# A change to a kernel

A Trainium2 kernel in Tile for eight cores. Each change is traced through the code before it is run; then its result is given, and at the end why.

## The inputs

From the reference program:

~~~python
kernel_name = 'mk_sandwich_d1_jaxref_r4_a9d572'
~~~

The reference program's inputs, by name, type and shape, before any split over the cores:

~~~text
L0_attn_x: bfloat16 [4, 512, 512]
L0_attn_W_xproj: bfloat16 [96, 512]
L0_attn_W_dt: bfloat16 [512, 64]
L0_attn_b_dt: bfloat16 [512]
L0_attn_A_log: bfloat16 [512, 16]
L0_attn_D_param: bfloat16 [512]
L0_ffn_router_w: bfloat16 [32, 512]
L0_ffn_e_bias: bfloat16 [32]
L0_ffn_W_gate: bfloat16 [32, 512, 256]
L0_ffn_W_up: bfloat16 [32, 512, 256]
L0_ffn_W_down: bfloat16 [32, 256, 512]
L0_ffn_shared_gate: bfloat16 [512, 512]
L0_ffn_shared_up: bfloat16 [512, 512]
L0_ffn_shared_down: bfloat16 [512, 512]
~~~

## The kernel

This version passes the check below. Lines that stand in the diff are not repeated here, as marked.

~~~python
import contextlib
import ml_dtypes
import numpy as np
from concourse import bass, mybir
from concourse.replica_groups import (
    PhysicalAddress,
    get_dma_mask_from_physical,
    logical_to_physical_core_id,
)
BF = mybir.dt.bfloat16
F32 = mybir.dt.float32
OP = mybir.AluOpType
AF = mybir.ActivationFunctionType
AX = mybir.AxisListType
ALL = ("core_a", "core_b", "hbm")
GROUPS = [list(range(8))]
CAP = 80
def input_shard_spec():
    return {
        "L0_attn_x": (("core_a", "core_b"), None, None),
        "L0_attn_W_dt": ("hbm", None),
        "L0_attn_b_dt": ("hbm",),
        "L0_attn_A_log": ("hbm", None),
        "L0_ffn_W_gate": (ALL, None, None),
        "L0_ffn_W_up": (ALL, None, None),
        "L0_ffn_W_down": (ALL, None, None),
    }
def rank_phys(arm, r):
    return logical_to_physical_core_id(arm.logical - arm.logical % 8 + r, arm.node_id_4)
def peer(arm, r):
    ph = rank_phys(arm, r)
    pa = PhysicalAddress.from_phys(ph, node_id=arm.node_id_4)
    return dict(
        pid=pa.pnc,
        routing_id=pa.rid,
        dma_engine_mask=get_dma_mask_from_physical(arm.pa.phys, ph),
    )
def engines_of(arm, src, dst):
    return bin(get_dma_mask_from_physical(rank_phys(arm, src), rank_phys(arm, dst))).count("1")
def const_bf():
    c = np.zeros((128, 704), np.float32)
    i = np.arange(128)
    c[:, 0:128] = np.eye(128)
    c[:, 128:256] = i[:, None] < i[None, :]
    c[:, 256:384] = 1.0
    c[:, 384:704] = np.repeat(np.arange(80), 4)[None, :]
# ... lines 47 to 54 stand in the diff
    return c
def kernel(tc, ins, outs):
    nc = tc.nc
    POOL = mybir.EngineType.Pool
    x = ins["L0_attn_x"]
    out = outs[0][:].rearrange("b t d -> (b t) d")
    pid_v = nc.vector.partition_id()
    half_v = pid_v % 2
    tile_v = (pid_v // 2) * 4 + half_v
    with contextlib.ExitStack() as st:
        cp = st.enter_context(tc.sbuf_pool(name="const", bufs=1))
        wk = st.enter_context(tc.sbuf_pool(name="work", bufs=2))
        pp = st.enter_context(tc.psum_pool(name="ps", bufs=1))
        dp = st.enter_context(tc.tile_pool(name="dr", bufs=1, space=bass.MemoryType.DRAM))
        est = contextlib.ExitStack()
        ep = est.enter_context(tc.sbuf_pool(name="early", bufs=1))
        def ps(shape, dt=F32, name="g"):
            return pp.tile(shape, dt, tag="g", bufs=6, name=name)
        def yb(shape, name):
            return pp.tile(shape, F32, tag="y", bufs=2, name=name)
        LNEXP, SILU = "natural_log_exp_and_others", "silu_and_others"
        nc.scalar.preload_act_table_set(LNEXP)
        xs = ep.tile([128, 4, 512], BF, name="xs")
        cbt = nc.inline_tensor(const_bf(), name="cbt")
        cft = nc.inline_tensor(const_f32(), name="cft")
        cb = cp.tile([128, 704], BF, name="cb")
        cf = cp.tile([128, 610], F32, name="cf")
        wxp = ep.tile([96, 512], BF, name="wxp")
        wdt = ep.tile([128, 2, 64], BF, name="wdt")
        wdtT = ep.tile([65, 256], BF, name="wdtT")
        alog = ep.tile([128, 2, 16], BF, name="alog")
        dpar = ep.tile([128, 512], BF, name="dpar")
        rw = ep.tile([32, 512], BF, name="rw")
        ebias = cp.tile([128, 32], BF, name="ebias")
        SY = nc.sync
        SY.dma_start(out=xs[:, 0, :], in_=x[0, 0:128, :])
        SY.dma_start(out=xs[:, 1, :], in_=x[0, 128:256, :])
        SY.dma_start(out=wxp[:], in_=ins["L0_attn_W_xproj"][:, :])
        SY.dma_start(out=cb[:], in_=cbt[:])
        SY.dma_start(out=wdt[:], in_=ins["L0_attn_W_dt"][:].rearrange("(b p) r -> p b r", p=128))
        SY.dma_start(out=wdtT[64:65, :], in_=ins["L0_attn_b_dt"][:].unsqueeze(0))
        SY.dma_start(out=alog[:], in_=ins["L0_attn_A_log"][:].rearrange("(b p) n -> p b n", p=128))
        SY.dma_start(out=xs[:, 2, :], in_=x[0, 256:384, :])
        SY.dma_start(out=xs[:, 3, :], in_=x[0, 384:512, :])
        SY.dma_start(out=cf[:], in_=cft[:])
# ... lines 100 to 106 stand in the diff
        def weight_prep():
            pt = ps([128, 4, 96], BF)
            for k in range(4):
                nc.tensor.transpose(pt[:, k, :], wxp[:, k * 128 : (k + 1) * 128], ident[0:96, 0:96])
            nc.vector.tensor_copy(wxpT[:], pt[:])
            pt = ps([64, 2, 128], BF)
            for b in range(2):
                nc.tensor.transpose(pt[:, b, :], wdt[:, b, :], ident)
            nc.vector.tensor_copy(wdtT[0:64, :], pt[:].rearrange("p b d -> p (b d)"))
            nc.scalar.activation(aneg[:], alog[:], AF.Exp)
            nc.gpsimd.tensor_scalar(aneg[:], aneg[:], -1.0, None, OP.mult)
        wxpT = ep.tile([128, 4, 96], BF, name="wxpT")
        aneg = ep.tile([128, 2, 16], F32, name="aneg")
        mv = cp.tile([128, 4, 2], F32, name="mv")
        rs0 = cp.tile([128, 4], F32, name="rs0")
        ln0 = cp.tile([128, 4], F32, name="ln0")
        nm0 = cp.tile([128, 4], F32, name="nm0")
        xn = ep.tile([128, 4, 512], BF, name="xn")
        BC = [ep.tile([128, 2, 16, 256], BF, name=f"BC{s}") for s in range(2)]
        delta = [ep.tile([128, 2, 256], F32, name=f"delta{s}") for s in range(2)]
# ... lines 127 to 147 stand in the diff
            for k in range(4):
                nc.tensor.matmul(xd[:], wxpT[:, k, :], xnT[:, k, :], start=(k == 0), stop=(k == 3))
            bcT = ep.tile([96, 256], BF, name=f"bcT{s}")
            nc.vector.tensor_copy(bcT[64:96, :], xd[64:96, :])
            draw = ep.tile([65, 256], BF, name=f"draw{s}")
            nc.gpsimd.memset(draw[64:65, :], 1.0)
# ... lines 154 to 184 stand in the diff
        rwT = cp.tile([128, 4, 32], BF, name="rwT")
        pt = ps([128, 4, 32], BF)
# ... lines 187 to 229 stand in the diff
                    cnt[0] += 1
                    for i in range(4):
# ... lines 232 to 242 stand in the diff
                    for i in range(4):
# ... lines 244 to 249 stand in the diff
        RA = [cp.tile([128, 8, 64], BF, name=f"RA{j}") for j in range(2)]
        r1 = yD
        x2h = cp.tile([128, 2, 512], BF, name="x2h")
        x2l = cp.tile([128, 2, 512], BF, name="x2l")
        hT = cp.tile([128, 4, 256], BF, name="hT")
        lT = cp.tile([128, 4, 256], BF, name="lT")
        nm1 = cp.tile([128, 2], F32, name="nm1")
        pay = cp.tile([128, 2, 64], BF, name="pay")
        wgt = cp.tile([128, 2, 32], BF, name="wgt")
        def exchange(j, yps):
            ysb = cp.tile([128, 2, 256], BF, name=f"ysb{j}")
            nc.scalar.copy(ysb[:], yps[:])
            with tc.collective(replica_groups=GROUPS, shared_outs=[yc[j][:]], sems=1, alternate_barrier_sems=True, stream="e1") as cc:
                (sm,) = cc.sems
                for arm in tc.SwitchCoreId([POOL], n=256):
                    me = arm.logical % 8
                    hf = me % 2
                    cc.remote_dma(yc[j][:, hf, :], ysb[:, 1 - hf, :], remote_sem=sm, **peer(arm, me ^ 1))
                    cc.remote_dma(yc[j][:, hf, :], ysb[:, hf, :], remote_sem=sm, **peer(arm, me))
                    cc.wait_inc(sm, engines_of(arm, me, me) + engines_of(arm, me ^ 1, me), acquire=[yc[j][:]])
        def front(j, after_logits=None, after_pos=None):
            def t1x(name, w=1, dt=F32):
                return cp.tile([128, w], dt, name=f"{name}{j}")
            mv1, mv2 = t1x("mv1", 2), t1x("mv2", 2)
            rs1, rs2, nm2, lt = t1x("rs1"), t1x("rs2"), t1x("nm2"), t1x("lt")
            nc.vector.tensor_tensor(yD[:, j, :], yD[:, j, :], yc[j][:].rearrange("p a d -> p (a d)"), OP.add)
            bs = wk.tile([128, 6], F32, name="bs")
            nc.vector.bn_stats(bs[:], yD[:, j, :])
            nc.vector.bn_aggr(mv1[:], bs[:])
            rstd_of(rs1[:], mv1[:, 1:2], lt[:])
            nc.vector.scalar_tensor_tensor(r1[:, j, :], yD[:, j, :], rs1[:], xo[:, j, :], OP.mult, OP.add)
            bs = wk.tile([128, 6], F32, name="bs")
            nc.vector.bn_stats(bs[:], r1[:, j, :])
            nc.vector.bn_aggr(mv2[:], bs[:])
            rstd_of(rs2[:], mv2[:, 1:2], lt[:])
            nc.vector.scalar_tensor_tensor(nm2[:], mv2[:, 0:1], -1.0, rs2[:], OP.mult, OP.mult)
            x2f = wk.tile([128, 512], F32, tag="f512", bufs=1, name="x2f")
            nc.vector.tensor_scalar(x2h[:, j, :], r1[:, j, :], rs2[:], nm2[:], OP.mult, OP.add)
            nc.scalar.activation(x2f[:], r1[:, j, :], AF.Identity, bias=nm2[:], scale=rs2[:])
            nc.vector.tensor_tensor(x2l[:, j, :], x2f[:], x2h[:, j, :], OP.subtract)
            nc.vector.scalar_tensor_tensor(nm1[:, j : j + 1], mv1[:, 0:1], -1.0, rs1[:], OP.mult, OP.mult)
            with tc.collective(replica_groups=GROUPS, shared_outs=[XA[j][:]], sems=1, stream="xa") as cc:
                (sm,) = cc.sems
                inc = cc.remote_dma_broadcast_einops(XA[j][:], x2h[:, j, :], remote_sem=sm, repeat="R p f -> S p R f")
                cc.wait_inc(sm, inc, acquire=[XA[j][:]])
            jt = slice(j * 128, (j + 1) * 128)
            for src, dst in ((x2h, hT), (x2l, lT)):
                pt = ps([128, 4, 128], BF)
                for k in range(4):
                    nc.tensor.transpose(pt[:, k, :], src[:, j, k * 128 : (k + 1) * 128], ident)
                nc.scalar.copy(dst[:, :, jt], pt[:])
            lg = ps([128, 32])
            for k in range(4):
                nc.tensor.matmul(lg[:], hT[:, k, jt], rwT[:, k, :], start=(k == 0), stop=False)
            for k in range(4):
                nc.tensor.matmul(lg[:], lT[:, k, jt], rwT[:, k, :], start=False, stop=(k == 3))
            sco, sc = t1x("sco", 32), t1x("sc", 32)
            sco_i = nc.scalar.activation(sco[:], lg[:], AF.Exp, scale=-1.0)
            if after_logits is not None:
                after_logits(sco_i)
            nc.vector.tensor_scalar(sco[:], sco[:], 1.0, None, OP.add)
            nc.vector.reciprocal(sco[:], sco[:])
            nc.vector.tensor_tensor(sc[:], sco[:], ebias[:], OP.add)
            scg = sc[:].rearrange("p (g e) -> p g e", e=4)
            M = cp.tile([128, 8, 2], F32, name=f"M{j}")
            N = cp.tile([128, 8, 2], F32, name=f"N{j}")
            t1, t2, t3 = t1x("t1", 8), t1x("t2", 8), t1x("t3", 8)
            nc.vector.tensor_tensor(M[:], scg[:, :, 0:2], scg[:, :, 2:4], OP.max)
            nc.vector.tensor_tensor(N[:], scg[:, :, 0:2], scg[:, :, 2:4], OP.min)
            nc.vector.tensor_tensor(t1[:], M[:, :, 0], M[:, :, 1], OP.max)
            nc.vector.tensor_tensor(t2[:], M[:, :, 0], M[:, :, 1], OP.min)
            nc.vector.tensor_tensor(t3[:], N[:, :, 0], N[:, :, 1], OP.max)
            nc.vector.tensor_tensor(t2[:], t2[:], t3[:], OP.max)
            nc.vector.tensor_tensor(t1[:], t1[:], t2[:], OP.add)
            g8, e8, msk = t1x("g8", 8), t1x("e8", 8), t1x("msk", 32)
            mk, wun, wsum, big = t1x("mk", 32, BF), t1x("wun", 32), t1x("wsum"), t1x("big", 32)
            nc.vector.max(g8[:], t1[:])
            nc.vector.scalar_tensor_tensor(msk[:].rearrange("p (g e) -> p g e", e=4), t1[:].unsqueeze(2).to_broadcast([128, 8, 4]), g8[:, 2:3], scg, OP.is_ge, OP.mult)
            nc.vector.tensor_tensor(msk[:], msk[:], cf[:, 2:34], OP.add)
            nc.vector.max(e8[:], msk[:])
            nc.vector.tensor_scalar(mk[:], msk[:], e8[:, 3:4], None, OP.is_ge)
            pos = ps([128, 2, 32])
            nc.tensor.matmul(pos[:, 0, :], tri, mk[:], start=True, stop=True)
            nc.tensor.matmul(pos[:, 1, :], ones, mk[:], start=True, stop=True)
            if after_pos is not None:
                after_pos()
            nc.vector.tensor_scalar(big[:], mk[:], -1000.0, 1000.0, OP.mult, OP.add)
            nc.vector.tensor_tensor(pay[:, j, 0:32], pos[:, 0, :], big[:], OP.add)
            nc.vector.tensor_copy(pay[:, j, 32:64], pos[:, 1, :])
            with tc.collective(replica_groups=GROUPS, shared_outs=[RA[j][:]], sems=1, stream="ra") as cc:
                (sm,) = cc.sems
                inc = cc.remote_dma_broadcast_einops(RA[j][:], pay[:, j, :], remote_sem=sm, repeat="R p f -> S p R f")
                cc.wait_inc(sm, inc, acquire=[RA[j][:]])
            nc.vector.scalar_tensor_tensor(wun[:], msk[:], e8[:, 3:4], sco[:], OP.is_ge, OP.mult, accum_out=wsum[:])
            nc.vector.tensor_scalar(wsum[:], wsum[:], 1e-20, None, OP.add)
            nc.vector.reciprocal(wsum[:], wsum[:])
            nc.vector.tensor_scalar(wgt[:, j, :], wun[:], wsum[:], 2.5, OP.mult, OP.mult)
        wg = cp.tile([128, 4, 4, 256], BF, name="wg")
        wu = cp.tile([128, 4, 4, 256], BF, name="wu")
# ... lines 349 to 364 stand in the diff
        yps0 = scan(0)
# ... lines 366 to 394 stand in the diff
        for j in range(2):
            nc.vector.tensor_copy(totw[:, :, :, j, :], RA[j][:, :, bass.ds(pid_v * 4 + 32, 4)].rearrange("p (b h) e -> p e b h", h=2))
        totwf = totw[:].rearrange("p e b j h -> p (e b j h)")
        nc.vector.tensor_tensor_scan(pin[:].rearrange("p e t -> p (e t)"), cf[:, 34:98], totwf, 0.0, OP.mult, OP.add)
        nc.vector.tensor_tensor(pin[:].rearrange("p e t -> p (e t)"), pin[:].rearrange("p e t -> p (e t)"), totwf, OP.subtract)
        pg = cp.tile([128, 2, 4, 2, 4], BF, name="pg")
        S = lp.tile([128, 2, 8, CAP, 4], BF, name="S")
        pinv = pin[:].rearrange("p e (b j h) -> p j b h e", j=2, h=2)
        for j in range(2):
# ... lines 404 to 466 stand in the diff
                for ib in range(2):
                    for k in range(4):
# ... lines 469 to 498 stand in the diff
            lt3 = cp.tile([128, 1], F32, name=f"lt3{j}")
            fin = cp.tile([128, 512], BF, name=f"fin{j}")
            bs = wk.tile([128, 6], F32, name="bs")
            nc.vector.bn_stats(bs[:], po[j][:])
            nc.vector.bn_aggr(mv3[:], bs[:])
            rstd_of(rs3[:], mv3[:, 1:2], lt3[:])
            nc.vector.scalar_tensor_tensor(nm3[:], mv3[:, 0:1], -1.0, rs3[:], OP.mult, OP.mult)
            nc.vector.tensor_tensor(nm3[:], nm3[:], nm1[:, j : j + 1], OP.add)
            ff = wk.tile([128, 512], F32, tag="f512", bufs=1, name="ff")
            for q in range(2):
                qs = slice(q * 256, (q + 1) * 256)
                nc.scalar.activation(ff[:, qs], po[j][:, qs], AF.Identity, bias=nm3[:], scale=rs3[:])
                nc.vector.tensor_tensor(fin[:, qs], ff[:, qs], r1[:, j, qs], OP.add)
            with tc.collective(replica_groups=GROUPS, shared_outs=[XA[j][:]], sems=2, alternate_barrier_sems=True, stream=f"gt{j}") as cc:
                for arm in tc.SwitchCoreId([POOL], n=256):
                    me = arm.logical % 8
                    if me == 0:
                        cc.wait_entry_barrier(synchronizes=[XA[j][:]])
                        cc.wait_inc(cc.sems[0], sum(engines_of(arm, r, 0) for r in range(1, 4)), acquire=[XA[j][:, 1:4, :]])
                        cc.wait_inc(cc.sems[1], sum(engines_of(arm, r, 0) for r in range(4, 8)), acquire=[XA[j][:, 4:8, :]])
                    else:
                        cc.remote_dma(XA[j][:, me, :], fin[:], remote_sem=cc.sems[me // 4], **peer(arm, 0))
            nc.sync.dma_start(out=ov[:, j, 0, 0], in_=fin[:])
            nc.sync.dma_start(out=ov[:, j, 0, 1], in_=XA[j][:, 1, :])
            nc.scalar.dma_start(out=ov[:, j, 1], in_=XA[j][:, 2:4, :])
            nc.sync.dma_start(out=ov[:, j, 2], in_=XA[j][:, 4:6, :])
            nc.scalar.dma_start(out=ov[:, j, 3], in_=XA[j][:, 6:8, :])
~~~

## The check

Each version is built for the chip and then run in the instruction-level simulator with its race detector on. The run must end, and the outputs must be finite and agree with the reference within bounds. A version can fail by a data race, a semaphore race, a deadlock, NaN or inf, wrong values, a read of memory that it has not written, or a refusal by the build. The simulator fills memory that was never written with NaN and refuses most reads of bytes that still belong to an earlier tile. Tile gives a tile its slot at its first write; tiles of one tag take their slots in the order in which the code first writes them, while other ready work may be reordered; a deadlock over slots is found when the kernel is built.

## Change 1, to the kernel above

~~~diff
--- before.py
+++ after.py
@@ -47,8 +47,9 @@
     return c.astype(ml_dtypes.bfloat16)
 def const_f32():
     c = np.zeros((128, 34 + 64 + 512), np.float32)
-    c[:, 0] = np.arange(128)
-    c[:, 1] = 1e-5
+    p = np.arange(128)
+    c[:, 0] = p % 64
+    c[:, 1] = np.where(p % 32 < 16, 64 + p % 32, -1)
     c[:, 2:34] = -(np.arange(32) + 1) * 1e-30
     c[:, 34:98] = np.arange(64) % 16 != 0
     c[:, 98:610] = np.arange(512) % 16 != 0
@@ -100,7 +101,7 @@
         epst = cp.tile([128, 1], F32, name="epst")
         nc.vector.memset(epst[:], 1e-5)
         ident, tri, ones, iota = cb[:, 0:128], cb[:, 128:256], cb[:, 256:384], cb[:, 384:704]
-        slotp, eps = cf[:, 0:1], epst[:]
+        slotab, slotc, eps = cf[:, 0:1], cf[:, 1:2], epst[:]
         def rstd_of(dst, var, tmp):
             nc.scalar.activation(tmp, var, AF.Ln, bias=eps)
             nc.scalar.activation(dst, tmp, AF.Exp, scale=-0.5)
@@ -127,21 +128,23 @@
         u = [ep.tile([128, 2, 256], BF, name=f"u{s}") for s in range(2)]
         last_bc = [None]
         Bfirst = []
-        def pre(s):
+        def pre(s, weights=None):
             for t in (2 * s, 2 * s + 1):
                 bs = wk.tile([128, 6], F32, name="bs")
                 nc.vector.bn_stats(bs[:], xs[:, t, :])
                 nc.vector.bn_aggr(mv[:, t, :], bs[:])
             tt = slice(2 * s, 2 * s + 2)
             rstd_of(rs0[:, tt], mv[:, tt, 1], ln0[:, tt])
+            if weights is not None:
+                weights()
             nc.vector.scalar_tensor_tensor(nm0[:, tt], mv[:, tt, 0], -1.0, rs0[:, tt], OP.mult, OP.mult)
             for t in (2 * s, 2 * s + 1):
                 nc.vector.tensor_scalar(xn[:, t, :], xs[:, t, :], rs0[:, t : t + 1], nm0[:, t : t + 1], OP.mult, OP.add)
             xnT = ep.tile([128, 4, 256], BF, name=f"xnT{s}")
             for kk in range(2):
                 pt = ps([128, 2, 256], BF)
-                for k in range(2):
-                    for t in range(2):
+                for t in range(2):
+                    for k in range(2):
                         nc.tensor.transpose(pt[:, k, t * 128 : (t + 1) * 128], xn[:, 2 * s + t, (2 * kk + k) * 128 : (2 * kk + k + 1) * 128], ident)
                 (nc.vector.tensor_copy if kk else nc.scalar.copy)(xnT[:, 2 * kk : 2 * kk + 2, :], pt[:])
             xd = ps([96, 256])
@@ -154,31 +157,35 @@
             nc.scalar.copy(draw[0:64, :], xd[0:64, :])
             bcd = dp.tile([32, 256], BF, name=f"bcd{s}")
             nc.sync.dma_start(out=bcd[:], in_=bcT[64:96, :])
-            if s == 0:
-                for hf in range(2):
-                    bp = ps([128, 2, 256])
-                    for i in range(2):
-                        n = 2 * hf + i
-                        nc.tensor.matmul(bp[:, i, :], ident[64:96, 64 + n : 65 + n].to_broadcast([32, 128]), bcT[64:96, :], start=True, stop=True)
-                    Bfirst.append(bp)
-            for g, w in (((1, 0), (0, 1), (2, 0), (1, 1), (3, 0), (2, 1), (3, 1), (0, 0)) if s == 0 else [(g, w) for g in range(4) for w in range(2)]):
-                if True:
-                    last_bc[0] = nc.sync.dma_start(
-                        out=BC[s][:, w, 4 * g : 4 * g + 4, :].rearrange("p n l -> p (n l)"),
-                        in_=bcd[16 * w + 4 * g : 16 * w + 4 * g + 4, :].rearrange("n l -> (n l)").unsqueeze(0).to_broadcast([128, 1024]),
-                    )
+            for g, w in ((1, 0), (0, 1), (2, 0), (1, 1), (3, 0), (2, 1), (3, 1), (0, 0)) if s == 0 else [(g, w) for g in range(4) for w in range(2)]:
+                last_bc[0] = nc.sync.dma_start(
+                    out=BC[s][:, w, 4 * g : 4 * g + 4, :].rearrange("p n l -> p (n l)"),
+                    in_=bcd[16 * w + 4 * g : 16 * w + 4 * g + 4, :].rearrange("n l -> (n l)").unsqueeze(0).to_broadcast([128, 1024]),
+                )
             z = ps([128, 2, 256])
+            na = ep.tile([128, 2, 256], F32, name="na")
             for b in range(2):
                 nc.tensor.matmul(z[:, b, :], wdtT[:, b * 128 : (b + 1) * 128], draw[:], start=True, stop=True)
-            na = ep.tile([128, 2, 256], F32, name="na")
-            nc.scalar.activation(na[:], z[:], AF.Abs)
-            nc.scalar.activation(na[:], na[:], AF.Exp, scale=-1.0)
-            nc.scalar.activation(na[:], na[:], AF.Ln, bias=1.0)
-            nc.vector.scalar_tensor_tensor(delta[s][:], z[:], 0.0, na[:], OP.max, OP.add)
-            nc.vector.tensor_tensor(u[s][:], delta[s][:], xnT[:, bass.ds(half_v * 2, 2), :], OP.mult)
-        weight_prep()
-        pre(0)
-        pre(1)
+                if s == 0 and b == 0:
+                    for hf in range(2):
+                        bp = ps([128, 2, 256])
+                        for i in range(2):
+                            n = 2 * hf + i
+                            nc.tensor.matmul(bp[:, i, :], ident[64:96, 64 + n : 65 + n].to_broadcast([32, 128]), bcT[64:96, :], start=True, stop=True)
+                        Bfirst.append(bp)
+            def softplus(b):
+                nc.scalar.activation(na[:, b, :], z[:, b, :], AF.Abs)
+                nc.scalar.activation(na[:, b, :], na[:, b, :], AF.Exp, scale=-1.0)
+                nc.scalar.activation(na[:, b, :], na[:, b, :], AF.Ln, bias=1.0)
+                nc.vector.scalar_tensor_tensor(delta[s][:, b, :], z[:, b, :], 0.0, na[:, b, :], OP.max, OP.add)
+                nc.vector.tensor_tensor(u[s][:, b : b + 1, :], delta[s][:, b : b + 1, :], xnT[:, bass.ds(half_v * 2 + b, 1), :], OP.mult)
+            softplus(0)
+            return softplus
+        with tc.manual_schedule(engines={mybir.EngineType.PE, mybir.EngineType.Activation, mybir.EngineType.DVE}):
+            sp0 = pre(0, weight_prep)
+            dbx0 = ep.tile([128, 4, 256], BF, name="dbx", bufs=3)
+            for hf in range(2):
+                nc.vector.tensor_tensor(dbx0[:, 2 * hf : 2 * hf + 2, :], u[0][:, 0:1, :].to_broadcast([128, 2, 256]), Bfirst[hf][:], OP.mult)
         SY.dma_start(out=dpar[:], in_=ins["L0_attn_D_param"][:].unsqueeze(0).to_broadcast([128, 512]))
         SY.dma_start(out=rw[:], in_=ins["L0_ffn_router_w"][:, :])
         SY.dma_start(out=ebias[:], in_=ins["L0_ffn_e_bias"][:].unsqueeze(0).to_broadcast([128, 32]))
@@ -187,43 +194,38 @@
         for k in range(4):
             nc.tensor.transpose(pt[:, k, :], rw[:, k * 128 : (k + 1) * 128], ident[0:32, 0:32])
         nc.scalar.copy(rwT[:], pt[:])
+        def own_tokens():
+            for j in range(2):
+                own = bass.ds(half_v + 2 * j, 1)
+                nc.vector.tensor_copy(rso[:, j : j + 1], rs0[:, own])
+                nc.vector.tensor_copy(nmo[:, j : j + 1], nm0[:, own])
+                nc.vector.tensor_copy(xo[:, j, :].unsqueeze(1), xs[:, own, :])
+                nc.scalar.activation(yD[:, j, :], xo[:, j, :], AF.Identity, bias=nmo[:, j : j + 1], scale=rso[:, j : j + 1])
+                nc.gpsimd.tensor_tensor(yD[:, j, :], yD[:, j, :], dpar[:], OP.mult)
         xo = cp.tile([128, 2, 512], F32, name="xo")
         yD = cp.tile([128, 2, 512], F32, name="yD")
         rso = cp.tile([128, 2], F32, name="rso")
         nmo = cp.tile([128, 2], F32, name="nmo")
-        for j in range(2):
-            own = bass.ds(half_v + 2 * j, 1)
-            nc.vector.tensor_copy(rso[:, j : j + 1], rs0[:, own])
-            nc.vector.tensor_copy(nmo[:, j : j + 1], nm0[:, own])
-            nc.vector.tensor_copy(xo[:, j, :].unsqueeze(1), xs[:, own, :])
-            nc.scalar.activation(yD[:, j, :], xo[:, j, :], AF.Identity, bias=nmo[:, j : j + 1], scale=rso[:, j : j + 1])
-            nc.gpsimd.tensor_tensor(yD[:, j, :], yD[:, j, :], dpar[:], OP.mult)
         zero = cp.tile([128, 512], BF, name="zero")
         nc.gpsimd.memset(zero[:], 0.0)
-        carry = ep.tile([128, 2, 16, 1], BF, name="carry")
         NDA = 3
         dAt = [ep.tile([128, 4, 256], F32, name=f"dAt{i}") for i in range(NDA)]
         for t_ in dAt:
             nc.gpsimd.memset(t_[:, :, 0:1], 0.0)
         dA0 = ep.tile([128, 2, 16], F32, name="dA0")
         cnt = [0]
-        ON_POOL = {(0, 0, 3), (0, 1, 1), (0, 1, 3), (1, 0, 1), (1, 0, 3), (1, 1, 1)}
+        ON_POOL = {(0, 0, 3), (0, 1, 2), (1, 0, 1), (1, 0, 3), (1, 1, 1), (1, 1, 3)}
+        dcar = ep.tile([128, 2, 16, 1], F32, name="dcar")
         def scan(s):
             yps = yb([128, 2, 256], f"yps{s}")
             nc.tensor.matmul(yps[:].rearrange("p a d -> p (a d)"), zero[:, 0:128], zero[:], start=True, stop=False, skip_group_check=True)
-            if s == 1:
-                for b in range(2):
-                    nc.gpsimd.tensor_scalar(dA0[:, b, :], aneg[:, b, :], delta[1][:, b, 0:1], None, OP.mult)
-                nc.scalar.activation(dA0[:], dA0[:], AF.Exp)
-                nc.gpsimd.tensor_tensor(dA0[:], dA0[:], carry[:].rearrange("p b n o -> p b (n o)"), OP.mult)
             for b in range(2):
                 for g in range(4):
                     gs = slice(4 * g, 4 * g + 4)
-                    dbx = ep.tile([128, 4, 256], BF, name="dbx", bufs=3)
                     if (s, b, g) == (0, 0, 0):
-                        for hf in range(2):
-                            nc.vector.tensor_tensor(dbx[:, 2 * hf : 2 * hf + 2, :], u[s][:, b : b + 1, :].to_broadcast([128, 2, 256]), Bfirst[hf][:], OP.mult)
+                        dbx = dbx0
                     else:
+                        dbx = ep.tile([128, 4, 256], BF, name="dbx", bufs=3)
                         eng = nc.gpsimd if (s, b, g) in ON_POOL else nc.vector
                         eng.tensor_tensor(dbx[:], u[s][:, b : b + 1, :].to_broadcast([128, 4, 256]), BC[s][:, 0, gs, :], OP.mult)
                     dA = dAt[cnt[0] % NDA]
@@ -232,11 +234,15 @@
                         n = 4 * g + i
                         nc.scalar.activation(dA[:, i, 1:256], delta[s][:, b, 1:256], AF.Exp, scale=aneg[:, b, n : n + 1])
                     if s == 1:
-                        nc.gpsimd.tensor_tensor(dbx[:, :, 0:1], dbx[:, :, 0:1], dA0[:, b, gs].unsqueeze(2), OP.add)
+                        nc.vector.tensor_tensor(dbx[:, :, 0:1], dbx[:, :, 0:1], dcar[:, b, gs, :], OP.add)
                     h = ep.tile([128, 4, 256], BF, name="hh", bufs=4)
-                    nc.vector.tensor_tensor_scan(h[:].rearrange("p n l -> p (n l)"), dA[:].rearrange("p n l -> p (n l)"), dbx[:].rearrange("p n l -> p (n l)"), 0.0, OP.mult, OP.add)
+                    step = 4 if s == 0 else 2
+                    for i in range(0, 4, step):
+                        nc.vector.tensor_tensor_scan(*[v[:, i : i + step, :].rearrange("p n l -> p (n l)") for v in (h, dA, dbx)], 0.0, OP.mult, OP.add)
+                    if (s, b, g) == (0, 0, 0):
+                        second_half()
                     if s == 0:
-                        nc.gpsimd.tensor_copy(carry[:, b, gs, :], h[:, :, 255:256])
+                        nc.vector.tensor_tensor(dcar[:, b, gs, :], h[:, :, 255:256], dA0[:, b, gs].unsqueeze(2), OP.mult)
                     hc = ep.tile([128, 4, 256], BF, name="hc", bufs=3)
                     eng = nc.vector if (s, b, g) == (1, 1, 3) else nc.gpsimd
                     eng.tensor_tensor(hc[:], h[:], BC[s][:, 1, gs, :], OP.mult)
@@ -244,6 +250,8 @@
                         last = b == 1 and g == 3 and i == 3
                         for t in range(2):
                             nc.tensor.matmul(yps[:, t, b * 128 : (b + 1) * 128], hc[:, i, t * 128 : (t + 1) * 128], ident, start=False, stop=last, skip_group_check=True)
+                    if s * 8 + b * 4 + g >= 3:
+                        ffn_piece()
             return yps
         yc = [cp.tile([128, 2, 256], BF, name=f"yc{j}") for j in range(2)]
         XA = [cp.tile([128, 8, 512], BF, name=f"XA{j}") for j in range(2)]
@@ -349,16 +357,28 @@
         wd = cp.tile([128, 4, 2, 512], BF, name="wd")
         shT = [cp.tile([128, 4, 512], BF, name="sh" + nm) for nm in ("gate", "up", "down")]
         sgT, suT, sdT = shT
-        def load_ffn():
+        pieces = []
+        for w, nm in enumerate(("gate", "up", "down")):
+            raw = wk.tile([128, 4, 512], BF, name="shraw", bufs=3)
+            pieces += [(w, raw, k) for k in range(4)]
+        def ffn_piece():
+            if pieces:
+                w, raw, k = pieces.pop(0)
+                pt = ps([128, 512], BF)
+                for b in range(4):
+                    nc.tensor.transpose(pt[:, b * 128 : (b + 1) * 128], raw[:, b, k * 128 : (k + 1) * 128], ident)
+                nc.scalar.copy(shT[w][:, k, :], pt[:])
+        def second_half():
+            sp0(1)
+            sp1 = pre(1)
+            sp1(1)
+            for b in range(2):
+                nc.gpsimd.tensor_scalar(dA0[:, b, :], aneg[:, b, :], delta[1][:, b, 0:1], None, OP.mult)
+            nc.scalar.activation(dA0[:], dA0[:], AF.Exp)
+            own_tokens()
             with tc.issue_after(last_bc[0].ins):
-                for tr, nm in zip(shT, ("gate", "up", "down")):
-                    raw = wk.tile([128, 4, 512], BF, name="shraw", bufs=3)
-                    nc.sync.dma_start(out=raw[:], in_=ins["L0_ffn_shared_" + nm][:].rearrange("(b p) d -> p b d", p=128))
-                    for k in range(4):
-                        pt = ps([128, 512], BF)
-                        for b in range(4):
-                            nc.tensor.transpose(pt[:, b * 128 : (b + 1) * 128], raw[:, b, k * 128 : (k + 1) * 128], ident)
-                        nc.scalar.copy(tr[:, k, :], pt[:])
+                for w, nm in enumerate(("gate", "up", "down")):
+                    nc.sync.dma_start(out=pieces[4 * w][1][:], in_=ins["L0_ffn_shared_" + nm][:].rearrange("(b p) d -> p b d", p=128))
                 nc.sync.dma_start(out=wg[:], in_=ins["L0_ffn_W_gate"][:].rearrange("e (k p) i -> p e k i", p=128))
                 nc.sync.dma_start(out=wu[:], in_=ins["L0_ffn_W_up"][:].rearrange("e (k p) i -> p e k i", p=128))
                 nc.sync.dma_start(out=wd[:], in_=ins["L0_ffn_W_down"][:].rearrange("e (k p) d -> p e k d", p=128))
@@ -366,29 +386,29 @@
         exchange(0, yps0)
         front(0)
         yps1 = scan(1)
-        load_ffn()
         exchange(1, yps1)
         est.close()
         lp = st.enter_context(tc.sbuf_pool(name="late", bufs=1))
         HsT = lp.tile([128, 4, 256], BF, name="HsT")
-        def shared(ib):
+        hold = []
+        def shared_mm(ib):
             gu = ps([128, 2, 256])
             for w, sT in enumerate((sgT, suT)):
                 for k in range(4):
                     nc.tensor.matmul(gu[:, w, :], sT[:, k, ib * 128 : (ib + 1) * 128], hT[:, k, :], start=(k == 0), stop=(k == 3))
             sg = wk.tile([128, 256], F32, name="sg")
             nc.scalar.activation(sg[:], gu[:, 0, :], AF.Silu)
+            return ib, sg, gu
+        def shared_mul(ib, sg, gu):
             nc.vector.tensor_tensor(HsT[:, ib, :], sg[:], gu[:, 1, :], OP.mult)
         def after_logits(ins_):
             with tc.issue_after(ins_.ins):
                 nc.scalar.preload_act_table_set(SILU)
-            shared(0)
-            shared(1)
+            hold.append(shared_mm(0))
         def after_pos():
-            shared(2)
-            shared(3)
+            hold.append(shared_mm(1))
         PE = mybir.EngineType.PE
-        late = st.enter_context(tc.manual_schedule(engines={PE}))
+        late = st.enter_context(tc.manual_schedule(engines={PE, mybir.EngineType.DVE}))
         front(1, after_logits, after_pos)
         totw = cp.tile([128, 4, 4, 2, 2], F32, name="totw")
         pin = cp.tile([128, 4, 16], F32, name="pin")
@@ -404,63 +424,68 @@
             nc.vector.tensor_tensor(pg[:, j], RA[j][:, :, bass.ds(pid_v * 4, 4)].rearrange("p (b h) e -> p b h e", h=2), pinv[:, j], OP.add)
         for j in range(2):
             for q in range(4):
-                s_ins = nc.vector.tensor_tensor(
+                nc.vector.tensor_tensor(
                     S[:, j, 2 * q : 2 * q + 2],
                     pg[:, j, q].unsqueeze(2).to_broadcast([128, 2, CAP, 4]),
                     iota.rearrange("p (s e) -> p s e", e=4).unsqueeze(1).to_broadcast([128, 2, CAP, 4]),
                     OP.is_equal,
                 )
-                if j == 0 and q == 3:
-                    mid_s = s_ins
+                if j == 0:
+                    shared_mul(*hold[q]) if q < 2 else None
+        def to_slots(src, name):
+            pt = ps([32, 2, 128], BF)
+            for j in range(2):
+                nc.tensor.transpose(pt[:, j, :], src[j], ident)
+            sT = lp.tile([32, 256], BF, name=name + "T")
+            nc.scalar.copy(sT[:], pt[:].rearrange("p j t -> p (j t)"))
+            sd = dp.tile([4, 8, 256], BF, name=name + "d")
+            nc.sync.dma_start(out=sd[:].rearrange("e r t -> r e t"), in_=sT[:])
+            dst = lp.tile([128, 3, 8, 256], BF, name=name)
+            for ch, rows in ((0, 64), (1, 64), (2, 32)):
+                for q in range(128 // rows):
+                    e = q + 2 * ch if ch < 2 else q
+                    nc.sync.dma_start(
+                        out=dst[q * rows : (q + 1) * rows, ch].rearrange("p r t -> p (r t)"),
+                        in_=sd[e : e + 1].rearrange("e r t -> e (r t)").to_broadcast([rows, 2048]),
+                    )
+            return dst
+        WB = to_slots([wgt[:, j, :] for j in range(2)], "WB")
         tota = lp.tile([128, 32, 4, 2, 2], F32, name="tota")
         pall = lp.tile([128, 32, 16], F32, name="pall")
         for j in range(2):
             nc.scalar.copy(tota[:, :, :, j, :], RA[j][:, :, 32:64].rearrange("p (b h) e -> p e b h", h=2))
         totaf = tota[:].rearrange("p e b j h -> p (e b j h)")
-        ST = []
-        pwd = dp.tile([64, 256], BF, name="pwd")
-        pwT = lp.tile([64, 256], BF, name="pwT")
-        with tc.issue_after(mid_s.ins):
-            nc.vector.tensor_tensor_scan(pall[:].rearrange("p e t -> p (e t)"), cf[:, 98:610], totaf, 0.0, OP.mult, OP.add)
-            pws = []
-            for j in range(2):
-                off = cp.tile([128, 32], F32, name=f"off{j}")
-                tv = bass.ds(tile_v + 2 * j, 1)
-                nc.vector.tensor_tensor(off[:].unsqueeze(2), pall[:, :, tv], tota[:].rearrange("p e b j h -> p e (b j h)")[:, :, tv], OP.subtract)
-                pw = cp.tile([128, 64], BF, name=f"pw{j}")
-                nc.vector.tensor_tensor(pw[:, 0:32], pay[:, j, 0:32], off[:], OP.add)
-                nc.gpsimd.tensor_copy(pw[:, 32:64], wgt[:, j, :])
-                pws.append(pw)
+        nc.vector.tensor_tensor_scan(pall[:].rearrange("p e t -> p (e t)"), cf[:, 98:610], totaf, 0.0, OP.mult, OP.add)
+        pws = []
+        for j in range(2):
+            off = cp.tile([128, 32], F32, name=f"off{j}")
+            tv = bass.ds(tile_v + 2 * j, 1)
+            nc.vector.tensor_tensor(off[:].unsqueeze(2), pall[:, :, tv], tota[:].rearrange("p e b j h -> p e (b j h)")[:, :, tv], OP.subtract)
+            pw = cp.tile([128, 32], BF, name=f"pw{j}")
+            nc.vector.tensor_tensor(pw[:], pay[:, j, 0:32], off[:], OP.add)
+            pws.append(pw[:])
         XT = lp.tile([128, 4, 4, CAP], BF, name="XT")
         xps = [ps([128, CAP, 4]) for _ in range(4)]
         def disp(t):
             j, r = t // 8, t % 8
             for k in range(4):
                 nc.tensor.matmul(xps[k][:], XA[j][:, r, k * 128 : (k + 1) * 128], S[:, j, r], start=(t == 0), stop=(t == 15))
-        for t in range(10):
+        for t in range(9):
             disp(t)
-        pt = ps([64, 2, 128], BF)
-        for j in range(2):
-            nc.tensor.transpose(pt[:, j, :], pws[j][:], ident)
-        for t in range(10, 16):
+        ST = to_slots(pws, "ST")
+        for t in range(9, 16):
             disp(t)
-        nc.scalar.copy(pwT[:], pt[:].rearrange("p j t -> p (j t)"))
-        nc.sync.dma_start(out=pwd[:], in_=pwT[:])
-        for j in range(2):
-            S_ = lp.tile([CAP, 32, 128], BF, name=f"ST{j}")
-            W_ = lp.tile([CAP, 32, 128], BF, name=f"WB{j}")
-            nc.sync.dma_start(out=S_[:], in_=pwd[0:32, j * 128 : (j + 1) * 128].unsqueeze(0).to_broadcast([CAP, 32, 128]))
-            nc.sync.dma_start(out=W_[:], in_=pwd[32:64, j * 128 : (j + 1) * 128].unsqueeze(0).to_broadcast([CAP, 32, 128]))
-            ST.append((S_, W_))
         for k in range(4):
             (nc.vector.tensor_copy if k % 2 else nc.scalar.copy)(XT[:, k, :, :], xps[k][:].rearrange("p s e -> p e s"))
+        for ib in (2, 3):
+            hold.append(shared_mm(ib))
+        for e_ in hold[2:]:
+            shared_mul(*e_)
         po = [yb([128, 512], f"po{j}") for j in range(2)]
-        for j in range(2):
-            for ib in range(4):
-                nc.tensor.matmul(po[j][:], HsT[:, ib, j * 128 : (j + 1) * 128], sdT[:, ib, :], start=(ib == 0), stop=False)
-        Yall = lp.tile([CAP, 8, 4, 512], BF, name="Yall")
-        Ye = [lp.tile([CAP, 512], BF, name=f"Ye{e}") for e in range(4)]
-        Hes = []
+        Yall = lp.tile([128, 8, 3, 512], BF, name="Yall")
+        Ye = lp.tile([128, 3, 512], BF, name="Ye")
+        He = lp.tile([128, 4, 2, 96], BF, name="He")
+        nc.gpsimd.memset(He[:, :, :, CAP:96], 0.0)
         for e in range(4):
             gu = ps([128, 4, CAP])
             for w, ww in enumerate((wg, wu)):
@@ -469,30 +494,32 @@
                         nc.tensor.matmul(gu[:, 2 * w + ib, :], ww[:, e, k, ib * 128 : (ib + 1) * 128], XT[:, k, e, :], start=(k == 0), stop=(k == 3))
             sg = wk.tile([128, 2, CAP], F32, name="sge")
             silu_i = nc.scalar.activation(sg[:], gu[:, 0:2, :], AF.Silu)
-            He = wk.tile([128, 2, CAP], BF, name="He", bufs=4)
-            nc.vector.tensor_tensor(He[:], sg[:], gu[:, 2:4, :], OP.mult)
-            Hes.append(He)
+            nc.vector.tensor_tensor(He[:, e, :, 0:CAP], sg[:], gu[:, 2:4, :], OP.mult)
         with tc.issue_after(silu_i.ins):
             nc.scalar.preload_act_table_set(LNEXP)
-        with tc.collective(replica_groups=GROUPS, shared_outs=[Yall[:]], sems=4, stream="ya") as cc:
-            for e in range(4):
-                yp = ps([CAP, 512])
-                for ib in range(2):
-                    nc.tensor.matmul(yp[:], Hes[e][:, ib, :], wd[:, e, ib, :], start=(ib == 0), stop=(ib == 1))
-                nc.scalar.copy(Ye[e][:, 0:256], yp[:, 0:256])
-                nc.vector.tensor_copy(Ye[e][:, 256:512], yp[:, 256:512])
-                inc = cc.remote_dma_broadcast_einops(Yall[:, :, e, :], Ye[e][:], remote_sem=cc.sems[e], repeat="R p f -> S p R f")
-                cc.wait_inc(cc.sems[e], inc, acquire=[Yall[:, :, e, :]])
-        for j in range(2):
-            S_, W_ = ST[j]
-            nc.vector.tensor_scalar(S_[:], S_[:], slotp[0:CAP, :], None, OP.is_equal)
-            for q in range(2):
-                nc.vector.tensor_tensor(S_[:, 16 * q : 16 * q + 16], S_[:, 16 * q : 16 * q + 16], W_[:, 16 * q : 16 * q + 16], OP.mult)
+        with tc.collective(replica_groups=GROUPS, shared_outs=[Yall[:]], sems=3, stream="ya") as cc:
+            for ch in range(3):
+                yp = ps([128, 512])
+                rows = 32 if ch == 2 else 64
+                for q in range(128 // rows):
+                    e = q if ch == 2 else 2 * ch + q
+                    for ib in range(2):
+                        nc.tensor.matmul(yp[q * rows : (q + 1) * rows, :], He[:, e, ib, 64:96] if ch == 2 else He[:, e, ib, 0:64], wd[:, e, ib, :], start=(ib == 0), stop=(ib == 1))
+                nc.scalar.copy(Ye[:, ch, 0:256], yp[:, 0:256])
+                nc.vector.tensor_copy(Ye[:, ch, 256:512], yp[:, 256:512])
+                inc = cc.remote_dma_broadcast_einops(Yall[:, :, ch, :], Ye[:, ch, :], remote_sem=cc.sems[ch], repeat="R p f -> S p R f")
+                cc.wait_inc(cc.sems[ch], inc, acquire=[Yall[:, :, ch, :]])
+        for j in range(2):
+            for ib in range(4):
+                nc.tensor.matmul(po[j][:], HsT[:, ib, j * 128 : (j + 1) * 128], sdT[:, ib, :], start=(ib == 0), stop=False)
+        for ch in range(3):
+            nc.vector.tensor_scalar(ST[:, ch], ST[:, ch], slotc if ch == 2 else slotab, None, OP.is_equal)
+            nc.vector.tensor_tensor(ST[:, ch], ST[:, ch], WB[:, ch], OP.mult)
         ov = out.rearrange("(b j h p) d -> p j b h d", p=128, j=2, h=2)
         for j in range(2):
-            for e in range(4):
+            for ch in range(3):
                 for r in range(8):
-                    nc.tensor.matmul(po[j][:], ST[j][0][:, r * 4 + e, :], Yall[:, r, e, :], start=False, stop=(e == 3 and r == 7))
+                    nc.tensor.matmul(po[j][:], ST[:, ch, r, j * 128 : (j + 1) * 128], Yall[:, r, ch, :], start=False, stop=(ch == 2 and r == 7))
             mv3 = cp.tile([128, 2], F32, name=f"mv3{j}")
             rs3 = cp.tile([128, 1], F32, name=f"rs3{j}")
             nm3 = cp.tile([128, 1], F32, name=f"nm3{j}")
~~~

### Trace

1. Hunks in order.
 - Constants: `cf[:,0]` becomes p % 64 and `cf[:,1]` becomes 64 + p % 32 or -1. Names `slotab`, `slotc`.
 - `pre(s, weights)`: weight prep moved inside, transposes reordered, `bp` moved between the two `z` matmuls, softplus split by b. `pre(0)` and `dbx0` go under a manual schedule of PE, Activation and DVE.
 - `own_tokens`, `dcar` replaces `carry`, scan in steps of 4 or 2, `second_half` and `ffn_piece` called inside `scan`.
 - `pieces` and the `shraw` loads; `shared` split into `shared_mm` and `shared_mul`; DVE added to the late manual schedule.
 - `to_slots` through DRAM `sd`; `ST` and `WB` become [128,3,8,256]; `He` is padded to 96 slots, and `Ye` and `Yall` are re-laid in three chunks, with three semaphores.

2. Constants. Is `eps` still 1e-5? It is `epst[:]`, memset to 1e-5, so overwriting column 1 costs nothing. Columns 2:34, 34:98 and 98:610 are unchanged.

3. `pre(0)`, issue order. DVE: bn_stats and bn_aggr for tiles 0 and 1, then the `wxpT` and `wdtT` copies, nm0, xn, the kk=1 copy, `bcT`, delta, u, `dbx0`. PE: weight transposes, xnT transposes, xd, z b=0, four bp matmuls, z b=1. ACT: Ln, Exp, the `aneg` Exp, the kk=0 copy, draw, Abs, Exp, Ln. Does any engine wait for something placed later on another? The weight transposes need only DMA and `ident`; `wxpT` precedes xd; draw precedes z. No cycle appears.

4. PSUM tag "g", six slots. First writes run pt, pt, pt, pt, xd, z, bp0, bp1. The seventh and eighth reuse the first two, freed by the weight copies on DVE well before. `z` stays live until `sp0(1)`; the bp tiles end in `dbx0`. The next takers are the rwT pt and, in `second_half`, pt, pt, xd, z; at most a few are held. Closed.

5. Is `na`, with one slot, trapped? The first `na` ends with `sp0(1)`, which `second_half` issues before `pre(1)`, whose `softplus(0)` first writes the second `na`. Each closure carries its own z, na and xnT. Both b halves of u[0] and u[1] are written before any read: u[0][:,1] in `second_half` at trip (0,0,0), first read at (0,1,0).

6. `dcar`. At (0,0,0) the order is scan, `second_half()` (writes `dA0` = exp(aneg*delta1[0])), then `dcar = h[255]*dA0`. So `dA0` is written before its first read. At s=1, `dbx[:,:,0:1] += dcar` gives the old carry product. Two scans of two rows with initial 0.0 match one of four, because `dAt[:, :, 0:1]` is zero. `aneg` precedes it in `pre(0)`.

7. `own_tokens` writes xo, yD, rso, nmo inside `second_half`, before `front(0)` reads xo and yD; dpar's DMA is issued before `scan(0)`. `xs` and `rs0` are complete since `pre(1)` precedes it.

8. `ffn_piece`. It runs for indices 3 to 15, thirteen calls for twelve pieces; the thirteenth finds an empty list. `second_half` at index 0 reads `pieces[0]`, `[4]`, `[8]` while all twelve remain, and loads each raw tile. Three `shraw` slots hold three tiles. sdT, sgT, suT are all written before `shared_mm(0)`.

9. Late PE and DVE order. In `front(1)` "g" goes pt, pt, lg, gu0, pos, gu1. The WB pt is the seventh and takes a slot freed by an hT or lT copy. The ST pt beside the four xps needs gu0 or gu1 freed: `shared_mul(*hold[0])` follows S j=0 q=0 and `hold[1]` follows q=1; these wait only on RA, pg and Silu, not on xps. The ST pt is at most the fifth beside four xps. gu2 and gu3 come after the XT copies in code. `sg` has two slots: sg2 waits for mul0, which is earlier on DVE. PE waits at the ST transpose for `pw`, and DVE reaches `pw` without waiting on disp. No cycle.

10. `to_slots` indices. sT row r*4+e goes to sd[e, r, :], written through "e r t -> r e t", in the same element order as the 32 rows. The two sides are shaped [8,4,256] and [32,256]; does that break? Both hold 8192 elements in one order, and the SBUF side keeps its partitions in dim 0 as the Trainium skill's DMA page asks; the Trainium skill does not say that shapes must be equal. Chunk 0: q=0,1 gives e=0,1 on rows 0-63 and 64-127. Chunk 1: e=2,3. Chunk 2: q=0..3, 32 rows each, e=q. All 128 partitions are written in every chunk.

11. Slot match. Partition p in chunks 0 and 1 means slot p%64. In chunk 2, p%32 below 16 means slots 64-79, otherwise -1, which no position (at least 0) equals. Pad rows give 0*WB with WB finite. All 80 slots are covered once.

12. `He`. Silu product writes 0:80 and the GpSimd memset writes 80:96; the read 64:96 is fully written, in SBUF, legal for GpSimd. `yp` for chunk 2: outputs at partitions 0, 32, 64, 96, lhsT 128x32; for chunks 0 and 1 at 0 and 64. The Trainium skill's tensor page admits starts 0/32/64/96. Does `start` of one q clear another's bits? Its PSUM page limits the zero region to the written quadrants, and each q owns its own. All 128 rows of `Ye` are defined.

13. Exchange "ya": one semaphore per chunk, each waited with its own `inc`, acquiring `Yall[:, :, ch, :]`; the final matmul reads `Yall[:, r, ch, :]` with a 128-row contraction against `ST[:, ch, r, ...]`. po starts at ib=0 over the whole bank and stops at ch=2, r=7: 4 + 24 matmuls in one group. The y slots come from yps0 and yps1, copied out long before.

14. Space. ST+WB fall from 32 KiB to 24 KiB, Yall from 32 to 24 KiB; He adds 1.5 KiB to the late pool. dcar adds 64 bytes over carry. No growth worth a total.

15. Weighing. No fault follows from the printed lines. The riskiest new accesses are the reshaped DMA into `sd`, whose dim-0 partitions and equal element order close it, and the partition-96 output, allowed by the tensor page. The gu tiles held over `front(1)` close at `shared_mul(*hold[q])`. The forecast is that the version passes, with residual doubt about builder checks on those two operands.

Verdict before the run: it passes the check (chance of passing: 73 in 100).

### Result

The version passed the check.

## Why change 1 passed

A near version read memory that it had not written, or went out of bounds:

~~~text
concourse.bass_interp.WorkerFailure: Worker process crashed during simulation: 1 (exit code 1), 2 (exit code 1), 3 (exit code 1), 4 (exit code 1), 5 (exit code 1), 6 (exit code 1), 7 (exit code 1), 8 (exit code 1)
Worker 1 raised RuntimeError: Attempt to read data for sbuf tensor dA0_245 (id: 46) accessed memory that's uninitialized
(The other workers' errors are in this exception's `raised`, and on stderr.)
~~~

From that version to this one:

~~~diff
--- before.py
+++ after.py
@@ -240,4 +240,6 @@
                     for i in range(0, 4, step):
                         nc.vector.tensor_tensor_scan(*[v[:, i : i + step, :].rearrange("p n l -> p (n l)") for v in (h, dA, dbx)], 0.0, OP.mult, OP.add)
+                    if (s, b, g) == (0, 0, 0):
+                        second_half()
                     if s == 0:
                         nc.vector.tensor_tensor(dcar[:, b, gs, :], h[:, :, 255:256], dA0[:, b, gs].unsqueeze(2), OP.mult)
@@ -249,6 +251,4 @@
                         for t in range(2):
                             nc.tensor.matmul(yps[:, t, b * 128 : (b + 1) * 128], hc[:, i, t * 128 : (t + 1) * 128], ident, start=False, stop=last, skip_group_check=True)
-                    if (s, b, g) == (0, 0, 0):
-                        second_half()
                     if s * 8 + b * 4 + g >= 3:
                         ffn_piece()
~~~

It could most easily have broken at `dA0`. The change moves its writes out of `scan` into `second_half`: the `nc.gpsimd.tensor_scalar(dA0[:, b, :], ...)` products and the `AF.Exp` over them. A first reader now appears in the s = 0 pass: `nc.vector.tensor_tensor(dcar[:, b, gs, :], h[:, :, 255:256], dA0[:, b, gs].unsqueeze(2), OP.mult)`.

At trip (0,0,0) that reader runs only after `if (s, b, g) == (0, 0, 0): second_half()`, which stands between the scan and it. All of `dA0` is therefore written in code order first, and Tile orders the DVE read after the Pool and Activation writes. `delta[1]`, which those writes need, is complete because `pre(1)` and `sp1(1)` come earlier inside `second_half`.

The near version differs only in the place of this call: it stands after the `yps` matmuls, so `dcar` at (0,0,0) reads `dA0` before any line has written it. Its message names exactly that, a read of sbuf tensor `dA0_245` that is "uninitialized". Tile cannot repair this, because it orders accesses as the code writes them, and a later write is no producer for an earlier read. The rule comes from the check: a version can fail by a read of memory that it has not written, and this DVE read of `dA0` is one that the simulator refuses.

The trace in hindsight. The forecast was right. Step 6 decided it: scan, then `second_half()`, then the `dcar` product, so `dA0` is written before its first read. The near version's message confirms that this order matters. Step 15 ranked the `sd` DMA and the partition-96 output as riskiest; step 10 said that the skill does not say whether the shapes [8,4,256] and [32,256] must be equal. The pass settles for the builder and simulator that both are accepted and give the right values; on a chip, not run. Step 4's "at most a few are held" was left loose, and the build found no slot deadlock.

To carry over. When a tile's writes move into a helper that is called from inside a loop, check that the call stands before the first trip's earliest reader of that tile, not merely within the same trip.
